# A change to a kernel

A Trainium2 kernel in raw Bass. Each change is traced through the code before it is run; then its result is given, and at the end why.

## The inputs

From the reference program:

~~~python
kernel_name = 'mk_gnn_preln_d2_gnn_r32_8db48f'
~~~

The reference program's inputs, by name, type and shape:

~~~text
x: float32 [625, 512]
src: int32 [10000]
dst: int32 [10000]
edge_type_3: int32 [10000]
node_type_3: int32 [625]
L0_gnn_W_rel: float32 [3, 512, 512]
L0_gnn_b_rel: float32 [3, 512]
L0_gnn_W_self: float32 [3, 512, 512]
L0_gnn_b_self: float32 [3, 512]
L1_gnn_W_qkv: float32 [1536, 512]
L1_gnn_b_qkv: float32 [1536]
L1_gnn_W_ff: float32 [512, 512]
L1_gnn_b_ff: float32 [512]
~~~

## The kernel

This version passes the check below. Parts that the changes do not touch are left out, as marked.

~~~python
from contextlib import ExitStack
import concourse.bass as bass
from concourse import mybir
F32 = mybir.dt.float32
F32R = mybir.dt.float32r
F16 = mybir.dt.float16
F8 = mybir.dt.float8e4
I32 = mybir.dt.int32
ALU = mybir.AluOpType
ACT = mybir.ActivationFunctionType
AX = mybir.AxisListType
P = 128
BIG = 1.0e30
EPS = 1e-5
EXACT16 = 2048
def gnn_kernel(nc, x_d, src_d, dst_d, etype_d, ntype_d, wrel_d, brel_d, wself_d, bself_d,
               wqkv_d, bqkv_d, wff_d, bff_d, out_d):
    N, D = x_d.shape
    E = src_d.shape[0]
    R = wrel_d.shape[0]
    T = wself_d.shape[0]
    DK = 64
    H = D // DK
    KD = D // P
    NT = -(-N // P)
    NP = NT * P
    LAST = N - (NT - 1) * P
    EL = 125
    EC = E // EL
    WIN = 32
    NW = NP // WIN
    G = 6
    HALF = NP // 2
    NWT = R + T
    SCALE = float(DK) ** -0.5
    NS, NPR = 3, 6
    assert (N, D, E, R, T) == (625, 512, 10000, 3, 3) and EC * EL == E
    with ExitStack() as ctx:
        def sb(name, shape, dt):
            return ctx.enter_context(nc.sbuf_tensor(name, shape, dt))
        def sem(name):
            return ctx.enter_context(nc.semaphore(name))
# ... lines 43 to 48 left out
        ybuf = sb("ybuf", [P, 2, D], F32)
        edges_i = sb("edges_i", [EC, 3, EL], I32)
        edge_keys = sb("edge_keys", [P, 2, 96], F32)
        ntype_i = sb("ntype_i", [NT, P], I32)
# ... lines 53 to 58 left out
        bqk = sb("bqk", [P, 2 * KD], F32)
        chunk_mm = sb("chunk_mm", [EC, 2], F32)
        win_iota = sb("win_iota", [NW, 2], F32)
        c_iota = sb("c_iota", [NW, 2, EC], F32)
        cover = sb("cover", [NW, 3, EC], F32)
        win_c = sb("win_c", [NW, 4], F32)
        bounds = sb("bounds", [1, 3, 32], I32)
        bounds_f = sb("bounds_f", [1, 4, 32], F32)
        stats = sb("stats", [P, NT, 6], F32)
# ... lines 68 to 77 left out
        Z_BYTES = 2 * KD * NP * 4
        W_BYTES = 2 * KD * D * 4
        RAW_BYTES = KD * D * 4
        ctx.enter_context(nc.sbuf_tensor("arena", [P, 167936 // 4], F32))
        arena0 = nc.sbuf_base - 167936
        at_byte = {}
        def place(name, offset, shape, dt):
            t = nc.alloc_sbuf_tensor_at(name, shape, dt, offset=arena0 + offset)
            return t
        o_z1, o_z0 = 0, Z_BYTES
# ... lines 88 to 90 left out
        o_ss = o_r4 + 4 * 4 * D * 2 * 4
        hT = place("hT", o_z1, [P, 2, KD, NP], F32R)
        zT = [place("zT_even", o_z0, [P, 2, KD, NP], F32R), place("zT_odd", o_z1, [P, 2, KD, NP], F32R)]
        h2T = place("h2T", o_z1, [P, 2, KD, NP], F32R)
# ... lines 95 to 102 left out
        mcount = place("mcount", o_r4 + 39040, [P, 2, 512], F32)
        edges_f = place("edges_f", o_r4 + 60544, [EC, 2, EL], F32)
        mlog = place("mlog", o_r4 + 43136, [P, 2, 512], F32)
        self_sum = place("self_sum", o_ss, [P, NT, D], F32)
# ... lines 107 to 120 left out
        banks = ctx.enter_context(nc.psum_tensor("banks", [P, 8, 512], F32))
# ... lines 122 to 133 left out
        s_win = sem("s_win")
        s_adj = sem("s_adj")
        s_res = sem("s_res")
        s_var = sem("s_var")
        s_norm0 = sem("s_norm0")
# ... lines 139 to 152 left out
        s_mask = sem("s_mask")
        s_qk = sem("s_qk")
        s_kcp = sem("s_kcp")
        s_kcl = sem("s_kcl")
        s_sc = sem("s_sc")
        s_smax = sem("s_smax")
        s_exp = sem("s_exp")
        s_tr = sem("s_tr")
        s_pta = sem("s_pta")
        s_ptd = sem("s_ptd")
        s_pv = sem("s_pv")
        s_norm = sem("s_norm")
        s_rb = sem("s_rb")
        s_rsb = sem("s_rsb")
        s_msg = sem("s_msg")
        s_mhi = sem("s_mhi")
        s_mlo = sem("s_mlo")
        s_ff = sem("s_ff")
        s_xb = sem("s_xb")
        s_x1 = sem("s_x1")
        s_fin = sem("s_fin")
        s_out = [sem("s_out0"), sem("s_out1")]
        side = {w: [] for w in range(NW)}
        side[1] = [("hT", 0, 0), ("hT", 1, 0)]
        side[2] = [("hT", 2, 0), ("hT", 3, 0)]
        side[3] = [("hT", 4, 0), ("self", 0, 0)]
        for n in range(1, T * NT):
            side[3 + n].append(("self", n // NT, n % NT))
        def z_units(r):
            return [("z", r, dt, half) for dt in range(KD) for half in range(2)]
        schedule = [("cnt", half, 0) for half in range(2)] + z_units(0) + z_units(1)
        for it in range(NT):
            schedule += [("gemm", 0, it), ("m", it, 0), ("m", it, 1)]
        schedule += z_units(2)
        wt_units = [("wt", g, kt) for g in range(3) for kt in range(KD)]
        for it in range(NT):
            schedule += [("gemm", 1, it)] + wt_units[3 * it:3 * it + 3]
        schedule += [("wt", 3, 0), ("wt", 3, 1)]
        for it in range(NT):
            schedule.append(("gemm", 2, it))
            if it >= 2:
                schedule.append(("h2T", it - 2, 0))
            schedule.append(("ln", it))
            if it == 0:
                schedule += [("wt", 3, 2), ("wt", 3, 3)]
        schedule += [("v", 0, 0), ("v", 1, 0), ("h2T", 3, 0), ("v", 2, 0), ("h2T", 4, 0), ("v", 3, 0), ("v", 4, 0)]
        schedule += [("k", a, half) for a in range(KD) for half in range(2)]
        schedule += [("q", a, half) for a in range(KD) for half in range(2)]
        ring = [u for w in range(NW) for u in side[w]] + [u for u in schedule if u[0] not in ("gemm", "ln")]
        number = {u: n for n, u in enumerate(ring)}
        def bank(u):
            return banks[:, 5 + number[u] % 3, :]
        def used_weights(eng, q):
            if q < T:
                eng.wait_ge(s_unit, number[("self", q, NT - 1)] + 1)
            else:
                eng.wait_ge(s_gemm, q - T + 1)
        act_units = [u for u in ring if u[0] in ("hT", "z", "wt", "h2T", "q", "k")]
        act_done = {u: n + 1 for n, u in enumerate(act_units)}
        m_units = [u for u in ring if u[0] == "m"]
        def m_cols(part):
            return (0, 4 * P) if part == 0 else (4 * P, P)
        attention = []
        LAG = 3
        for m in range(NT * H + 8):
            if m < NT * H:
                attention += [("score", m), ("smax", m)]
            if 0 <= m - LAG < NT * H:
                attention.append(("turn", m - LAG))
                attention += [("fill", f) for f in range(NT * NT * H // 4) if (4 * f + 3) // NT == m - LAG]
            if m < NT * H:
                attention.append(("exp", m))
            if m >= 10 and (m - 10) % H == 0 and (m - 10) // H < NT:
                attention.append(("norm", (m - 10) // H))
            if m >= 11 and (m - 11) % H == 0 and (m - 11) // H < NT:
                attention.append(("rb", (m - 11) // H))
            if m >= LAG + 3 and (m - LAG - 3) % 2 == 0 and (m - LAG - 3) // 2 < NT * KD:
                attention.append(("pv", (m - LAG - 3) // 2))
            if m >= LAG + 10 and (m - LAG - 10) % H == 0:
                attention.append(("msg", (m - LAG - 10) // H))
            if m >= LAG + 11 and (m - LAG - 11) % H == 0:
                attention += [("ff", (m - LAG - 11) // H), ("out", (m - LAG - 11) // H)]
        WINDOW_CHUNKS, BOUNDS, EDGE_KEYS, MASKS, BIASES = 6, 9, 10, 14, 16
# ... lines 236 to 265 left out
        def _(pool):
# ... lines 267 to 271 left out
                                    pattern=[[-1, P]], channel_multiplier=1).then_inc(s_fill, 1)
            nc.gpsimd.iota(win_iota[:], [[WIN, 2]], base=0, channel_multiplier=WIN,
                           allow_small_or_imprecise_dtypes=True).then_inc(s_fill, 1)
            nc.gpsimd.iota(c_iota[:, 0, :], [[1, EC]], base=1, channel_multiplier=0,
                           allow_small_or_imprecise_dtypes=True).then_inc(s_fill, 1)
            nc.gpsimd.iota(c_iota[:, 1, :], [[-1, EC]], base=EC, channel_multiplier=0,
                           allow_small_or_imprecise_dtypes=True).then_inc(s_fill, 1)
            nc.gpsimd.memset(edge_keys[:], -1.0).then_inc(s_fill, 1)
            nc.gpsimd.iota(iota[:], [[1, R * NP]], base=0, channel_multiplier=0,
                           allow_small_or_imprecise_dtypes=True).then_inc(s_fill, 1)
            pool.wait_ge(s_fill, 4)
            nc.gpsimd.tensor_copy(ident16[:], ident[:]).then_inc(s_fill, 1)
            nc.gpsimd.memset(sel6[:], 0.0).then_inc(s_fill, 1)
            nc.gpsimd.memset(mask6[:], 0.0).then_inc(s_fill, 1)
            nc.gpsimd.memset(eps_c[:], EPS).then_inc(s_fill, 1)
            pool.wait_ge(s_fill, 11)
            for r in range(R):
                nc.gpsimd.memset(sel6[:, r, r:r + 1], 1.0).then_inc(s_fill, 1)
            def weights_lo(q, kt):
                pool.wait_ge(s_whi, q + 1)
                nc.gpsimd.tensor_tensor(w_hl[q % 2][:, 1, kt], raw[q % 2][:, kt],
                                        w_hl[q % 2][:, 0, kt].bitcast(F32), ALU.subtract).then_inc(s_wlo, 1)
            pieces = {0: [(0, 0), (0, 1)], 1: [(0, 2), (0, 3)]}
            for q, w0 in ((1, 4), (2, 9), (3, 14)):
                for kt in range(KD):
                    pieces[w0 + kt] = [(q, kt)]
            for w in range(NW):
                for q, kt in pieces.get(w, []):
                    weights_lo(q, kt)
                if 10 <= w < 10 + NT:
                    it = w - 10
                    pool.wait_ge(s_h16hi, it + 1)
                    nc.gpsimd.tensor_tensor(h16[:, 1, it, :], in0[:, it, :], h16[:, 0, it, :], ALU.subtract
                                            ).then_inc(s_h16lo, 1)
            for kt in range(KD):
                weights_lo(4, kt)
            for n, u in enumerate(m_units):
                _, it, part = u
                c0, cn = m_cols(part)
                pool.wait_ge(s_ln, n + 1)
                pool.wait_ge(s_ufree, number[u] + 1)
                nc.gpsimd.tensor_tensor(mask_add[:, it, c0:c0 + cn], mask_add[:, it, c0:c0 + cn],
                                        mlog[:, n % 2, 0:cn], ALU.subtract).then_inc(s_mask, 1)
            for kt in range(KD):
                weights_lo(5, kt)
            for it in range(NT):
                pool.wait_ge(s_bias, 80)
                pool.wait_ge(s_y, it + 1)
                nc.gpsimd.tensor_tensor(xs[:, it, :], xs[:, it, :], bff_rows[:], ALU.add).then_inc(s_xb, 1)
            pool.wait_ge(s_xb, NT)
            for a in range(KD):
                pool.wait_ge(s_qk, 4 * (a + 1))
                for hh in range(2):
                    me, other = 64 * hh, 64 - 64 * hh
# ... lines 326 to 336 left out
        def _(act):
# ... lines 338 to 347 left out
            def weights_hi(q):
                act.wait_ge(s_raw[q % 2], 16 * (q // 2 + 1))
                if q >= 2:
                    used_weights(act, q - 2)
                nc.scalar.activation(w_hl[q % 2][:, 0], raw[q % 2][:], ACT.Copy).then_inc(s_whi, 1)
            def standard_deviation(layer, t0, t1, count):
                act.wait_ge(s_var, count)
                nc.scalar.activation(rstd[:, layer, t0:t1, 0], mv[:, layer, t0:t1, 1], ACT.Sqrt,
                                     bias=eps_c[:]).then_inc(s_std, 1)
            def store_window(w):
                act.wait_ge(s_win, w + 1)
                nc.scalar.activation(adjT[:, :, :, w * WIN:(w + 1) * WIN],
                                     banks[:, w % 2, 0:NT * R * WIN].rearrange("p (t r i) -> p t r i", t=NT, r=R),
                                     ACT.Copy).then_inc(s_adj, 1)
            act.wait_ge(s_fill, 16)
            nc.scalar.activation(warm[:, 0:1], eps_c[:], ACT.Sqrt)
# ... lines 364 to 366 left out
            def rows0(it):
                nc.scalar.activation(in0[:, it, :], xs[:, it, :], ACT.Relu, bias=shift0[:, it:it + 1],
                                     scale=rstd[:, 0, it, 1:2]).then_inc(s_y0, 1)
            def h16_hi(it):
                act.wait_ge(s_y0, it + 1)
                nc.scalar.activation(h16[:, 0, it, :], in0[:, it, :], ACT.Copy).then_inc(s_h16hi, 1)
            for it in range(NT):
                rows0(it)
            def unit_part(u):
                kind = u[0]
                if kind not in ("hT", "z", "wt", "h2T", "q", "k"):
                    return
                act.wait_ge(s_unit, number[u] + 1)
                if kind == "hT":
                    it = u[1]
                    ins = nc.scalar.activation(hT[:, 0, :, it * P:(it + 1) * P],
                                               bank(u).rearrange("p (k i) -> p k i", k=KD), ACT.Copy)
                elif kind == "h2T":
                    it = u[1]
                    ins = nc.scalar.activation(h2T[:, 0, :, it * P:(it + 1) * P],
                                               bank(u).rearrange("p (k i) -> p k i", k=KD), ACT.Relu)
                elif kind == "z":
                    _, r, dt, half = u
                    if u == ("z", 0, 0, 0):
                        act.wait_ge(s_h16lo, NT)
                    ins = nc.scalar.activation(zT[r % 2][:, 0, dt, half * HALF:(half + 1) * HALF],
                                               bank(u)[:, 0:HALF], ACT.Copy)
                elif kind == "wt":
                    _, g, kt = u
                    if u == ("wt", 0, 0):
                        act.wait_ge(s_mask, len(m_units))
                    to = wqkvT[:, 0, kt, g * D:(g + 1) * D] if g < 3 else wffT[:, 0, kt, :]
                    ins = nc.scalar.activation(to, bank(u), ACT.Copy)
                else:
                    _, a, half = u
                    n = a if kind == "k" else KD + a
                    if n == 0:
                        act.wait_ge(s_keys, BIASES)
                    if n >= 2:
                        act.wait_ge(s_qk, 4 * (n - 1))
                    ins = nc.scalar.activation(qk_f[:, n % 2, half * HALF:(half + 1) * HALF], bank(u)[:, 0:HALF],
                                               ACT.Identity, bias=bqk[:, n:n + 1],
                                               scale=-SCALE if kind == "q" else 1.0)
                ins.then_inc(s_uhi, 1)
            w_at = {4: 1, 9: 2, 14: 3, 19: 4}
            for w in range(NW):
                if w >= 1:
                    for u in side[w - 1]:
                        unit_part(u)
                store_window(w)
                if w in w_at:
                    weights_hi(w_at[w])
                if 10 <= w < 10 + NT:
                    h16_hi(w - 10)
            n_ln = 0
            for u in schedule:
                if u == ("z", 2, 0, 0):
                    weights_hi(5)
                if u[0] == "m":
                    cn = m_cols(u[2])[1]
                    act.wait_ge(s_mc, n_ln + 1)
                    if n_ln >= 2:
                        act.wait_ge(s_mask, n_ln - 1)
                    nc.scalar.activation(mlog[:, n_ln % 2, 0:cn], mcount[:, n_ln % 2, 0:cn], ACT.Ln
                                         ).then_inc(s_ln, 1)
                    n_ln += 1
                    continue
                if u[0] == "ln":
                    standard_deviation(1, u[1], u[1] + 1, 2 + u[1])
                    if u[1] == NT - 1:
                        nc.scalar.activation(warm[:, 1:2], eps_c[:], ACT.Exp)
                    continue
                if u[0] == "gemm":
                    continue
                unit_part(u)
                if u[0] == "k" and u[2] == 1:
                    a = u[1]
# ... lines 444 to 478 left out
        def _(dve):
            links = [0]
            def chain(ins):
                links[0] += 1
                ins.then_inc(s_chain, 1)
                dve.wait_ge(s_chain, links[0])
# ... lines 485 to 492 left out
            def statistics(layer, it):
                chain(nc.vector.bn_stats(stats[:, it, :], xs[:, it, :]))
                return nc.vector.bn_aggr(mv[:, layer, it, :], stats[:, it, :])
            def normalise(layer, it, to):
                nc.vector.tensor_scalar(to, xs[:, it, :], mv[:, layer, it, 0:1], rstd[:, layer, it, 1:2],
                                        ALU.subtract, ALU.mult).then_inc(s_y, 1)
            dve.wait_ge(s_fill, 8)
            dve.wait_ge(s_prep, 1)
            low = banks[0:NW, 2, 0:EC]
            high = banks[0:NW, 2, EC:2 * EC]
            chain(nc.vector.tensor_scalar(cover[:, 0, :], low, win_iota[:, 1:2], None, ALU.is_lt))
            chain(nc.vector.scalar_tensor_tensor(out=cover[:, 1, :], in0=high, scalar=win_iota[:, 0:1],
# ... lines 505 to 507 left out
            chain(nc.vector.tensor_tensor_reduce(cover[:, 2, :], cover[:, 1, :], c_iota[:, 1, :], 1.0, 0.0,
                                                 ALU.mult, ALU.max, win_c[:, 0:1]))
            chain(nc.vector.tensor_scalar(win_c[:, 0:1], win_c[:, 0:1], -1.0, float(EC), ALU.mult, ALU.add))
            nc.vector.tensor_scalar(win_c[:, 2:3], win_c[:, 0:1], float(EC - 1), None, ALU.min
                                    ).then_inc(s_keys, 1)
            dve.wait_ge(s_x, 32)
            statistics(0, 0)
            dve.wait_ge(s_prep, 2)
            brow = banks[0:1, 3, 0:2 * NW]
            chain(nc.vector.tensor_copy(bounds_f[:, 0:2, 0:NW], brow.rearrange("p (b w) -> p b w", b=2)))
            chain(nc.vector.scalar_tensor_tensor(out=bounds_f[:, 2, 0:NW], in0=bounds_f[:, 0, 0:NW], scalar=1.0,
                                                 in1=bounds_f[:, 1, 0:NW], op0=ALU.add, op1=ALU.max))
            chain(nc.vector.tensor_tensor(bounds_f[:, 3, 0:NW], bounds_f[:, 2, 0:NW], bounds_f[:, 0, 0:NW],
                                          ALU.subtract))
            chain(nc.vector.tensor_reduce(bounds_f[:, 3, 31:32], bounds_f[:, 3, 0:NW], AX.X, ALU.max))
            nc.vector.tensor_copy(bounds[:, 0, 0:NW], bounds_f[:, 0, 0:NW]).then_inc(s_keys, 1)
            nc.vector.tensor_copy(bounds[:, 1, 0:NW], bounds_f[:, 2, 0:NW]).then_inc(s_keys, 1)
            nc.vector.tensor_copy(bounds[:, 2, 0:1], bounds_f[:, 3, 31:32]).then_inc(s_keys, 1)
            dve.wait_ge(s_prep, 3)
            nc.vector.tensor_copy(edge_keys[0:EL, :, 0:EC], banks[0:EL, 4, 0:2 * EC].rearrange("p (k c) -> p k c", k=2)
                                  ).then_inc(s_keys, 1)
            for it in range(1, NT):
                ins = nc.vector.bn_stats(stats[:, it, :], xs[:, it, :])
            links[0] += 1
            ins.then_inc(s_chain, 1)
            dve.wait_ge(s_keys, BOUNDS)
            lo = load_bounds(dve, nc, bounds, 0, NW, EC)
            hi = load_bounds(dve, nc, bounds, 1, NW, EC)
            widest = dve.value_load(bounds[0:1, 2, 0:1], min_val=1, max_val=EC)
            asked = [dve.alloc_register(name=f"asked_dve_{i}") for i in range(2)]
            for par in range(2):
                dve.reg_mov(asked[par], G // 2)
            dve.wait_ge(s_chain, links[0])
            for it in range(1, NT):
                ins = nc.vector.bn_aggr(mv[:, 0, it, :], stats[:, it, :])
            ins.then_inc(s_var, 1)
            def masks():
                for t in range(T):
                    nc.vector.tensor_scalar(type_mask[:, :, t], banks[:, 4, 160:160 + NT], float(t), None,
                                            ALU.is_equal).then_inc(s_keys, 1)
                dve.wait_ge(s_fill, 16)
                dve.wait_ge(s_keys, MASKS - 1)
                nc.vector.tensor_copy(mask6[:, :, R:R + T], type_mask[:]).then_inc(s_keys, 1)
            def biases():
                dve.wait_ge(s_prep, 4)
                nc.vector.tensor_copy(bqk[:, 0:KD], banks[:, 2, 176 + KD:176 + 2 * KD]).then_inc(s_keys, 1)
                nc.vector.tensor_scalar(bqk[:, KD:2 * KD], banks[:, 2, 176:176 + KD], -SCALE, None, ALU.mult
                                        ).then_inc(s_keys, 1)
            def factors0():
                dve.wait_ge(s_std, 1)
                chain(nc.vector.reciprocal(rstd[:, 0, :, 1], rstd[:, 0, :, 0]))
                nc.vector.scalar_tensor_tensor(out=shift0[:], in0=mv[:, 0, :, 0], scalar=-1.0, in1=rstd[:, 0, :, 1],
                                               op0=ALU.mult, op1=ALU.mult).then_inc(s_norm0, 1)
            def hot_group(w, c):
                par = w % 2
                for k in range(G):
                    if k % (G // 2) == 0:
                        dve.wait_ge(s_slot[par], dve.snap(asked[par], min_val=1, max_val=1 << 20))
                        dve.reg_add(asked[par], asked[par], G // 2)
                        g, n = slice(k, k + G // 2), G // 2
                        nc.vector.tensor_tensor(
                            dst_hot[:, par, g].rearrange("p g (r i) -> p g r i", r=R),
                            iota[:, :, w * WIN:(w + 1) * WIN].unsqueeze(1).broadcast_to([P, n, R, WIN]),
                            edge_keys[:, 1, bass.ds(c + k, n)].unsqueeze(2).unsqueeze(3)
                            .broadcast_to([P, n, R, WIN]), ALU.is_equal).then_inc(s_dst[par], n)
                    nc.vector.tensor_scalar(src_hot[:, par, k, :], iota[:, 0, :],
                                            edge_keys[:, 0, bass.ds(c + k, 1)], None, ALU.is_equal
                                            ).then_inc(s_src[par], 1)
            def further_groups(w):
                with dve.If(hi[w] > lo[w] + G):
                    with dve.Fori(lo[w] + G, hi[w], G) as c:
                        hot_group(w, c)
            def residual(w):
                dve.wait_ge(s_adj, w + 1)
                with dve.If(widest > EXACT16 // EL):
                    nc.vector.tensor_tensor(
                        adjT_res[:, :, :, w * WIN:(w + 1) * WIN],
                        banks[:, w % 2, 0:NT * R * WIN].rearrange("p (t r i) -> p t r i", t=NT, r=R),
                        adjT[:, :, :, w * WIN:(w + 1) * WIN], ALU.subtract, saturate=False)
                nc.vector.engine_nop().then_inc(s_res, 1)
            def unit_part(u):
                kind = u[0]
                b = bank(u)
                dve.wait_ge(s_unit, number[u] + 1)
                if u in act_done:
                    dve.wait_ge(s_uhi, act_done[u])
                if kind in ("hT", "h2T"):
                    it = u[1]
                    to = hT if kind == "hT" else h2T
                    nc.vector.scalar_tensor_tensor(
                        out=to[:, 1, :, it * P:(it + 1) * P], in0=b.rearrange("p (k i) -> p k i", k=KD), scalar=0.0,
                        in1=to[:, 0, :, it * P:(it + 1) * P].bitcast(F32), op0=ALU.max, op1=ALU.subtract
                    ).then_inc(s_ufree, 1)
                elif kind == "self":
                    _, t, it = u
                    m = type_mask[:, it, t:t + 1]
                    if t == 0:
                        nc.vector.tensor_scalar(self_sum[:, it, :], b, m, None, ALU.mult).then_inc(s_ufree, 1)
                    else:
                        dve.wait_ge(s_ufree, number[("self", t - 1, it)] + 1)
                        nc.vector.scalar_tensor_tensor(out=self_sum[:, it, :], in0=b, scalar=m,
                                                       in1=self_sum[:, it, :], op0=ALU.mult, op1=ALU.add
                                                       ).then_inc(s_ufree, 1)
                elif kind == "cnt":
                    half = u[1]
                    nc.vector.tensor_copy(cnt6[:, half * HALF:(half + 1) * HALF], b[0:R + T, 0:HALF]
                                          ).then_inc(s_ufree, 1)
                elif kind == "z":
                    _, r, dt, half = u
                    cols = slice(half * HALF, (half + 1) * HALF)
                    nc.vector.tensor_tensor(zT[r % 2][:, 1, dt, cols], b[:, 0:HALF],
                                            zT[r % 2][:, 0, dt, cols].bitcast(F32), ALU.subtract
                                            ).then_inc(s_ufree, 1)
                elif kind == "wt":
                    _, g, kt = u
                    to = (lambda part: wqkvT[:, part, kt, g * D:(g + 1) * D]) if g < 3 else \
                         (lambda part: wffT[:, part, kt, :])
                    nc.vector.tensor_tensor(to(1), b, to(0).bitcast(F32), ALU.subtract).then_inc(s_ufree, 1)
                elif kind == "m":
                    _, it, part = u
                    n = m_units.index(u)
                    c0, cn = m_cols(part)
                    if n >= 2:
                        dve.wait_ge(s_ln, n - 1)
                    nc.vector.tensor_scalar(mcount[:, n % 2, 0:cn], b[:, 0:cn], 1.0, None, ALU.max
                                            ).then_inc(s_mc, 1)
                    nc.vector.tensor_scalar(mask_add[:, it, c0:c0 + cn], b[:, 0:cn], 0.0, BIG,
                                            ALU.is_equal, ALU.mult).then_inc(s_ufree, 1)
                elif kind == "v":
                    jt = u[1]
                    dve.wait_ge(s_bias, 80)
                    nc.vector.tensor_tensor(v_sb[:, jt, :], b, bv_rows[:], ALU.add).then_inc(s_ufree, 1)
                elif kind == "q":
                    nc.vector.engine_nop().then_inc(s_ufree, 1)
                    if u[2] == 1:
                        split_q(u[1])
                else:
                    nc.vector.engine_nop().then_inc(s_ufree, 1)
                    if u[2] == 1:
                        split_k(u[1])
            def split_q(a):
                f = qk_f[:, (KD + a) % 2, :]
                for hh in range(2):
                    me = 64 * hh
                    nc.vector.tensor_copy(q_st[me:me + 64, 2 * a + hh, :], f[me:me + 64]).then_inc(s_qk, 1)
                for hh in range(2):
                    me, other = 64 * hh, 64 - 64 * hh
                    dve.wait_ge(s_qk, 4 * (KD + a) + hh + 1)
                    nc.vector.tensor_tensor(q_st[other:other + 64, 2 * a + hh, :], f[me:me + 64],
                                            q_st[me:me + 64, 2 * a + hh, :].bitcast(F32), ALU.subtract
                                            ).then_inc(s_qk, 1)
            def split_k(a):
                f = qk_f[:, a % 2, :]
                for hh in range(2):
                    me = 64 * hh
                    nc.vector.tensor_copy(k_hi[me:me + 64, 2 * a + hh, :], f[me:me + 64]).then_inc(s_qk, 1)
                for hh in range(2):
                    me = 64 * hh
                    dve.wait_ge(s_qk, 4 * a + hh + 1)
                    nc.vector.tensor_tensor(k_lo[me:me + 64, 2 * a + hh, :], f[me:me + 64],
                                            k_hi[me:me + 64, 2 * a + hh, :].bitcast(F32), ALU.subtract
                                            ).then_inc(s_qk, 1)
            dve.wait_ge(s_keys, EDGE_KEYS)
            dve.wait_ge(s_fill, 9)
            hot_group(0, lo[0])
            factors0()
            hot_group(1, lo[1])
            masks()
            for w in range(NW):
                further_groups(w)
                if w + 2 < NW:
                    hot_group(w + 2, lo[w + 2])
                if w == 2:
                    biases()
                residual(w)
                for u in side[w]:
                    unit_part(u)
            for u in schedule:
                if u[0] == "ln":
                    it = u[1]
                    dve.wait_ge(s_acc, it + 1)
                    chain(nc.vector.tensor_tensor(self_sum[:, it, :], banks[:, it, :], self_sum[:, it, :],
                                                  ALU.add))
                    chain(nc.vector.scalar_tensor_tensor(out=xs[:, it, :], in0=self_sum[:, it, :], scalar=0.0,
                                                         in1=xs[:, it, :], op0=ALU.max, op1=ALU.add))
                    statistics(1, it).then_inc(s_var, 1)
                    dve.wait_ge(s_std, 2 + it)
                    chain(nc.vector.reciprocal(rstd[:, 1, it, 1:2], rstd[:, 1, it, 0:1]))
                    if it >= 2:
                        dve.wait_ge(s_unit, number[("h2T", it - 2, 0)] + 1)
                    normalise(1, it, ybuf[:, it % 2, :])
                elif u[0] != "gemm":
                    unit_part(u)
            for step in attention:
                kind, n = step
# ... lines 703 to 743 left out
        def _(pe):
            mm = nc.tensor.matmul
            PASSES = ((0, 0), (0, 1), (1, 0))
            pe.wait_ge(s_fill, 4)
            pe.wait_ge(s_keys, 2)
            for k in range(2):
                ins = mm(banks[0:NW, 2, k * EC:(k + 1) * EC], chunk_mm[:, k:k + 1].broadcast_to([EC, NW]),
                         ident[0:EC, 0:EC], start=(k == 0), stop=True, skip_group_check=True)
            ins.then_inc(s_prep, 1)
            pe.wait_ge(s_keys, WINDOW_CHUNKS)
            for k, col in enumerate((2, 1)):
                ins = mm(banks[0:1, 3, k * NW:(k + 1) * NW], win_c[:, col:col + 1], ident[0:NW, 0:NW],
                         start=(k == 0), stop=True, skip_group_check=True)
            ins.then_inc(s_prep, 1)
            for k in range(2):
                nc.tensor.transpose(banks[0:EL, 4, k * EC:(k + 1) * EC], edges_f[:, k, :], ident[0:EC, 0:EC])
            nc.tensor.transpose(banks[:, 4, 160:160 + NT], ntype_f[:], ident[0:NT, 0:NT]).then_inc(s_prep, 1)
            pe.wait_ge(s_keys, BOUNDS)
            pe.wait_ge(s_fill, 16)
            lo = load_bounds(pe, nc, bounds, 0, NW, EC)
            hi = load_bounds(pe, nc, bounds, 1, NW, EC)
            widest = pe.value_load(bounds[0:1, 2, 0:1], min_val=1, max_val=EC)
            filled = [pe.alloc_register(name=f"filled_pe_{i}") for i in range(2)]
            for par in range(2):
                pe.sem_inc(s_slot[par], G)
                pe.reg_mov(filled[par], G // 2)
            def turn(w, first):
                par = w % 2
                for k in range(G):
                    if k % (G // 2) == 0:
                        count = pe.snap(filled[par], min_val=1, max_val=1 << 20)
                        pe.wait_ge(s_src[par], count)
                        pe.wait_ge(s_dst[par], count)
                        pe.reg_add(filled[par], filled[par], G // 2)
                    for jt in range(NT):
                        ins = mm(banks[:, w % 2, jt * R * WIN:(jt + 1) * R * WIN],
                                 src_hot[:, par, k, jt * P:(jt + 1) * P], dst_hot[:, par, k, :],
                                 start=(first and k == 0 and jt == 0), stop=True, skip_group_check=True)
                    ins.then_inc(s_slot[par], 1)
            def window(w):
                if w >= 2:
                    pe.wait_ge(s_res, w - 1)
                turn(w, True)
                with pe.If(hi[w] > lo[w] + G):
                    with pe.Fori(lo[w] + G, hi[w], G):
                        turn(w, False)
                mm(banks[:, w % 2, 500:501], ident16[:], ident16[:, 0:1], start=False, stop=True,
                   skip_group_check=True).then_inc(s_win, 1)
            def take_bank(u):
                if number[u] >= 3:
                    pe.wait_ge(s_ufree, number[u] - 2)
            def unit(u):
                kind = u[0]
                take_bank(u)
                b = bank(u)
                if kind in ("hT", "h2T"):
                    it = u[1]
                    if kind == "hT":
                        pe.wait_ge(s_y0, it + 1)
                        rows = in0[:, it, :]
                    else:
                        pe.wait_ge(s_y, it + 1)
                        rows = ybuf[:, it % 2, :]
                    for kt in range(KD):
                        ins = nc.tensor.transpose(b[:, kt * P:(kt + 1) * P], rows[:, kt * P:(kt + 1) * P], ident[:])
                elif kind == "self":
                    _, t, it = u
                    if it == 0:
                        pe.wait_ge(s_wlo, KD * (t + 1))
                    if t == 0:
                        pe.wait_ge(s_ufree, number[("hT", it, 0)] + 1)
                    ins = gemm(b, hT, it, w_hl[t % 2], 0, D)
                elif kind == "cnt":
                    half = u[1]
                    cols = slice(half * HALF, (half + 1) * HALF)
                    if half == 0:
                        pe.wait_ge(s_adj, NW)
                        pe.wait_ge(s_res, NW)
                        pe.wait_ge(s_keys, MASKS)
                        pe.wait_ge(s_fill, 16)
                    for it in range(NT):
                        a, z = max(it * P, half * HALF), min((it + 1) * P, (half + 1) * HALF)
                        if a < z:
                            mm(b[0:R + T, a - half * HALF:z - half * HALF], mask6[:, it, :],
                               ident16[:, a - it * P:z - it * P], start=(a == half * HALF), stop=False,
                               skip_group_check=True)
                    with pe.If(widest > EXACT16 // EL):
                        for r in range(R):
                            for jt in range(NT):
                                mm(b[0:R + T, 0:HALF], sel6[:, r, :], adjT_res[:, jt, r, cols], start=False,
                                   stop=False, skip_group_check=True)
                    for r in range(R):
                        for jt in range(NT):
                            ins = mm(b[0:R + T, 0:HALF], sel6[:, r, :], adjT[:, jt, r, cols], start=False,
                                     stop=(r == R - 1 and jt == NT - 1), skip_group_check=True)
                elif kind == "z":
                    _, r, dt, half = u
                    cols = slice(half * HALF, (half + 1) * HALF)
                    if (r, dt, half) == (0, 0, 0):
                        pe.wait_ge(s_h16lo, NT)
                    feats = slice(dt * P, (dt + 1) * P)
                    pairs = [(p, jt) for jt in range(NT) for p in range(2)]
                    def add(adj, pick, start, stop):
                        for n, (p, jt) in enumerate(pick):
                            ins = mm(b[:, 0:HALF], h16[:, p, jt, feats], adj[:, jt, r, cols],
                                     start=(start and n == 0), stop=(stop and n == len(pick) - 1),
                                     skip_group_check=True)
                        return ins
                    add(adjT, pairs[:-1], True, False)
                    with pe.If(widest > EXACT16 // EL):
                        add(adjT_res, pairs, False, False)
                    ins = add(adjT, pairs[-1:], False, True)
                elif kind == "m":
                    _, it, part = u
                    tiles = range(4) if part == 0 else range(4, NT)
                    items = [(r, jt) for jt in tiles for r in range(R)]
                    def add(adj, pick, start, stop):
                        for n, (r, jt) in enumerate(pick):
                            rows = (jt - tiles[0]) * P
                            ins = mm(b[:, rows:rows + P], adj[:, jt, r, it * P:(it + 1) * P], ident16[:],
                                     start=(start and n == 0), stop=(stop and n == len(pick) - 1),
                                     skip_group_check=True)
                        return ins
                    add(adjT, items[:-1], True, False)
                    with pe.If(widest > EXACT16 // EL):
                        add(adjT_res, items, False, False)
                    ins = add(adjT, items[-1:], False, True)
# ... lines 871 to 877 left out
                elif kind in ("q", "k"):
                    _, a, half = u
                    o = (0 if kind == "q" else D) + a * P
                    if u == ("k", 0, 0):
                        pe.wait_ge(s_ufree, number[("h2T", NT - 1, 0)] + 1)
                    n = 0
                    for kt in range(KD):
                        for pw, ph in PASSES:
                            ins = mm(b[:, 0:HALF], wqkvT[:, pw, kt, o:o + P],
                                     h2T[:, ph, kt, half * HALF:(half + 1) * HALF],
                                     start=(n == 0), stop=(n == 3 * KD - 1))
                            n += 1
# ... lines 890 to 893 left out
            def gemm(to, lhs, it, weights, c0, cn, start=True):
                n = 0
                for kt in range(KD):
                    for pl, pw in PASSES:
                        ins = mm(to, lhs[:, pl, kt, it * P:(it + 1) * P], weights[:, pw, kt, c0:c0 + cn],
                                 start=(start and n == 0), stop=(n == 3 * KD - 1), skip_group_check=True)
                        n += 1
                return ins
            for w in range(NW):
                window(w)
                for u in side[w]:
                    unit(u)
                if w == 1:
                    pe.wait_ge(s_bias, 80)
                    nc.tensor.transpose(banks[:, 2, 176:176 + 3 * KD], bqkv_r[:], ident[0:3 * KD, 0:3 * KD]
                                        ).then_inc(s_prep, 1)
            for u in schedule:
                if u[0] == "ln":
                    continue
# ... lines 913 to 927 left out
            for step in attention:
                kind, n = step
                if kind == "score":
# ... lines 931 to 936 left out
                    if n >= 2:
                        pe.wait_ge(s_smax, n - 1)
                    for half in range(2):
                        cols = slice(half * HALF, (half + 1) * HALF)
                        for p, k in enumerate((k_hi, k_lo)):
                            ins = mm(banks[:, 2 * (n % 2) + half, 0:HALF], q_st[:, h, it * P:(it + 1) * P],
                                     k[:, h, cols], start=(p == 0), stop=(p == 1))
                    ins.then_inc(s_sc, 1)
                elif kind == "turn":
                    pe.wait_ge(s_exp, n + 1)
                    if n == 0:
                        pe.wait_ge(s_ufree, len(ring))
                    for jt in range(NT):
                        s = n * NT + jt
# ... lines 951 to 982 left out
                elif kind == "ff":
# ... lines 984 to 991 left out
                    ins.then_inc(s_ff, 1)
def load_bounds(eng, nc, bounds, row, nw, last):
    _, values = nc.values_load_multi_w_load_instructions(
        bounds[0:1, row, 0:nw], engines=(eng.engine,), min_val=0, max_val=last,
        skip_runtime_bounds_check_because="the vector engine clamped them")
    return values
INPUTS = ["x", "src", "dst", "edge_type_3", "node_type_3", "L0_gnn_W_rel", "L0_gnn_b_rel", "L0_gnn_W_self",
          "L0_gnn_b_self", "L1_gnn_W_qkv", "L1_gnn_b_qkv", "L1_gnn_W_ff", "L1_gnn_b_ff"]
def kernel(**inputs):
# ... lines 1001 to 1005 left out
    for name in INPUTS:
        a = np.ascontiguousarray(inputs[name])
        arrays[f"in_{name}_dram"] = a
        args.append(nc.dram_tensor(f"in_{name}_dram", a.shape, mybir.dt.from_np(a.dtype), kind="ExternalInput").ap())
    shape = inputs["x"].shape
    args.append(nc.dram_tensor("out_0_dram", shape, F32, kind="ExternalOutput").ap())
# ... lines 1012 to 1015 left out
~~~

## The check

Each version is built for the chip and then run in the instruction-level simulator with its race detector on. The run must end, and the outputs must be finite and agree with the reference within bounds. A version can fail by a data race, a semaphore race, a deadlock, NaN or inf, wrong values, a read of memory that it has not written, or a refusal by the build. The simulator fills memory that was never written with NaN and refuses most reads of bytes that still belong to an earlier tile. The race detector takes semaphore waits and drains, with what follows from them, as order. Queue order serves between TensorE's matmuls and transposes, except in the row-tile case below; on another engine it does not order a compute instruction's write after an earlier compute instruction's read, whatever the distance. It also counts as data races, when nothing orders them, two engines on one PSUM bank and 32-partition quadrant, reads included; two matmuls from different row tiles of one tiling mode into one bank and quadrant; and two Pool instructions in which different Q7 cores both read or both write the same 16 partitions, the cores being counted from each operand's start partition. A wait on an engine's compute instruction covers its earlier compute instructions. Most reads of SBUF or PSUM bytes last written under another tensor's name are refused, padding included.

## Change 1, to the kernel above

~~~diff
--- before.py
+++ after.py
@@ -173,14 +173,17 @@
         s_fin = sem("s_fin")
         s_out = [sem("s_out0"), sem("s_out1")]
         side = {w: [] for w in range(NW)}
-        side[1] = [("hT", 0, 0), ("hT", 1, 0)]
-        side[2] = [("hT", 2, 0), ("hT", 3, 0)]
-        side[3] = [("hT", 4, 0), ("self", 0, 0)]
-        for n in range(1, T * NT):
-            side[3 + n].append(("self", n // NT, n % NT))
+        side[0] = [("hT", 0, 0), ("hT", 1, 0)]
+        for it in range(2, NT):
+            side[it - 1].append(("hT", it, 0))
+        for n in range(T * NT):
+            side[1 + n].append(("self", n // NT, n % NT))
+        first_half = [("cnt", 0, 0)] + [("z", 0, dt, 0) for dt in range(KD)]
+        for n, u in enumerate(first_half):
+            side[NW - len(first_half) + n].append(u)
         def z_units(r):
             return [("z", r, dt, half) for dt in range(KD) for half in range(2)]
-        schedule = [("cnt", half, 0) for half in range(2)] + z_units(0) + z_units(1)
+        schedule = [u for u in [("cnt", 1, 0)] + z_units(0) + z_units(1) if u not in first_half]
         for it in range(NT):
             schedule += [("gemm", 0, it), ("m", it, 0), ("m", it, 1)]
         schedule += z_units(2)
@@ -292,14 +295,14 @@
                 nc.gpsimd.tensor_tensor(w_hl[q % 2][:, 1, kt], raw[q % 2][:, kt],
                                         w_hl[q % 2][:, 0, kt].bitcast(F32), ALU.subtract).then_inc(s_wlo, 1)
             pieces = {0: [(0, 0), (0, 1)], 1: [(0, 2), (0, 3)]}
-            for q, w0 in ((1, 4), (2, 9), (3, 14)):
+            for q, w0 in ((1, 2), (2, 6), (3, 11)):
                 for kt in range(KD):
                     pieces[w0 + kt] = [(q, kt)]
             for w in range(NW):
                 for q, kt in pieces.get(w, []):
                     weights_lo(q, kt)
-                if 10 <= w < 10 + NT:
-                    it = w - 10
+                if 8 <= w < 8 + NT:
+                    it = w - 8
                     pool.wait_ge(s_h16hi, it + 1)
                     nc.gpsimd.tensor_tensor(h16[:, 1, it, :], in0[:, it, :], h16[:, 0, it, :], ALU.subtract
                                             ).then_inc(s_h16lo, 1)
@@ -408,7 +411,7 @@
                                                ACT.Identity, bias=bqk[:, n:n + 1],
                                                scale=-SCALE if kind == "q" else 1.0)
                 ins.then_inc(s_uhi, 1)
-            w_at = {4: 1, 9: 2, 14: 3, 19: 4}
+            w_at = {3: 1, 6: 2, 11: 3, 16: 4}
             for w in range(NW):
                 if w >= 1:
                     for u in side[w - 1]:
@@ -416,8 +419,10 @@
                 store_window(w)
                 if w in w_at:
                     weights_hi(w_at[w])
-                if 10 <= w < 10 + NT:
-                    h16_hi(w - 10)
+                if 8 <= w < 8 + NT:
+                    h16_hi(w - 8)
+            for u in side[NW - 1]:
+                unit_part(u)
             n_ln = 0
             for u in schedule:
                 if u == ("z", 2, 0, 0):
@@ -532,8 +537,6 @@
             ins.then_inc(s_chain, 1)
             dve.wait_ge(s_keys, BOUNDS)
             lo = load_bounds(dve, nc, bounds, 0, NW, EC)
-            hi = load_bounds(dve, nc, bounds, 1, NW, EC)
-            widest = dve.value_load(bounds[0:1, 2, 0:1], min_val=1, max_val=EC)
             asked = [dve.alloc_register(name=f"asked_dve_{i}") for i in range(2)]
             for par in range(2):
                 dve.reg_mov(asked[par], G // 2)
@@ -558,9 +561,9 @@
                 chain(nc.vector.reciprocal(rstd[:, 0, :, 1], rstd[:, 0, :, 0]))
                 nc.vector.scalar_tensor_tensor(out=shift0[:], in0=mv[:, 0, :, 0], scalar=-1.0, in1=rstd[:, 0, :, 1],
                                                op0=ALU.mult, op1=ALU.mult).then_inc(s_norm0, 1)
-            def hot_group(w, c):
+            def hot_group(w, c, ks=range(G)):
                 par = w % 2
-                for k in range(G):
+                for k in ks:
                     if k % (G // 2) == 0:
                         dve.wait_ge(s_slot[par], dve.snap(asked[par], min_val=1, max_val=1 << 20))
                         dve.reg_add(asked[par], asked[par], G // 2)
@@ -669,9 +672,12 @@
                                             ).then_inc(s_qk, 1)
             dve.wait_ge(s_keys, EDGE_KEYS)
             dve.wait_ge(s_fill, 9)
-            hot_group(0, lo[0])
+            hot_group(0, lo[0], range(0, G // 2))
             factors0()
+            hot_group(0, lo[0], range(G // 2, G))
             hot_group(1, lo[1])
+            hi = load_bounds(dve, nc, bounds, 1, NW, EC)
+            widest = dve.value_load(bounds[0:1, 2, 0:1], min_val=1, max_val=EC)
             masks()
             for w in range(NW):
                 further_groups(w)
@@ -789,6 +795,9 @@
                         turn(w, False)
                 mm(banks[:, w % 2, 500:501], ident16[:], ident16[:, 0:1], start=False, stop=True,
                    skip_group_check=True).then_inc(s_win, 1)
+            def adjacency_of(half):
+                pe.wait_ge(s_adj, NW // 2 * (half + 1))
+                pe.wait_ge(s_res, NW // 2 * (half + 1))
             def take_bank(u):
                 if number[u] >= 3:
                     pe.wait_ge(s_ufree, number[u] - 2)
@@ -816,9 +825,8 @@
                 elif kind == "cnt":
                     half = u[1]
                     cols = slice(half * HALF, (half + 1) * HALF)
+                    adjacency_of(half)
                     if half == 0:
-                        pe.wait_ge(s_adj, NW)
-                        pe.wait_ge(s_res, NW)
                         pe.wait_ge(s_keys, MASKS)
                         pe.wait_ge(s_fill, 16)
                     for it in range(NT):
@@ -839,6 +847,7 @@
                 elif kind == "z":
                     _, r, dt, half = u
                     cols = slice(half * HALF, (half + 1) * HALF)
+                    adjacency_of(half)
                     if (r, dt, half) == (0, 0, 0):
                         pe.wait_ge(s_h16lo, NT)
                     feats = slice(dt * P, (dt + 1) * P)
~~~

### Trace

1. The diff, in order.
 - `side` and `schedule`: hT and self units move earlier. `cnt` half 0 and the four `("z",0,dt,0)` units join the windows. This touches banks 5 to 7 and `s_unit`, `s_ufree`, `s_uhi`.
 - Pool: the `pieces` starts become 2, 6, 11, and h16 low parts run at w=8..12 (`s_wlo`, `s_h16lo`).
 - ACT: `w_at` becomes {3,6,11,16}, `h16_hi` runs at 8..12, and a new loop covers `side[NW-1]`.
 - DVE: the `hi` and `widest` loads move. `hot_group` gains `ks`, and `factors0` sits between the halves of group 0.
 - PE: `adjacency_of(half)` replaces the full waits on `s_adj` and `s_res` in cnt, and is added to z.

2. Shapes: N=625, so NT=5, NP=640, NW=20, HALF=320, KD=4.
 - side[0]=hT0,hT1; side[1]=hT2,self00; side[2]=hT3,self01; side[3]=hT4,self02; then one self each up to side[14].
 - side[15]=self(2,4),cnt0; side[16..19]=z(0,0..3,0). The highest self index is 1+14=15, and cnt0 starts at 20-5=15.
 - Numbers: hT0 0, hT1 1, hT2 2, self00 3, hT3 4, self01 5, hT4 6, self02 7, self03 8, self04 9, self(2,4) 19, cnt0 20, z 21 to 24, cnt1 25.
 - The filtered `schedule` holds each remaining cnt/z unit once, so no ring number is duplicated.

3. Do all engines walk the ring in one order? PE runs `side[w]` after `window(w)`, and DVE after `residual(w)`. ACT runs `side[w-1]` before `store_window(w)`. The last list would be dropped on ACT, but `for u in side[NW-1]: unit_part(u)` covers z(0,3,0). `act_done` comes from the ring, so `s_uhi` counts match.

4. Bank reuse: `pe.wait_ge(s_ufree, number[u] - 2)`.
 - self00 (3) waits for 1, which is hT0, freed by DVE in its w=0 pass. That pass needs ACT's hT0 copy, made before `store_window(1)`, and PE wrote hT0 before window 1.
 - self01 (5) waits for 3: hT2, DVE pass w=1. hT4 (6) waits for 4: self00, same pass.
 - cnt0 (20) waits for 18, and z000 (21) for 19.
 - With at most two units per list, unit n-3 never lies in the present list, so DVE needs nothing later from PE. No cycle appears.

5. Self units also wait for their hT. self03 needs `number[("hT",3,0)]+1`=5 and self04 needs 7. Both hT units are in side[2] and side[3], before them. For t=1, DVE waits for the t=0 unit five places back.

6. Early hT in side[0] waits `s_y0` 1 and 2. ACT issues `rows0` for all tiles before its window loop. Its statistics chain needs DVE's `factors0`, which now follows k=0..2 of group 0. Those three need `s_slot[0]>=3`; PE gives 6 after BOUNDS, before any unit. The second half waits for 6, also met. `asked` goes 3, 6, 9, as before the split, because k=0 and k=3 both start a half and set `g, n` inside.

7. Are `hi` and `widest` read too early? Their first uses are in `further_groups(0)` and `residual(0)`, after the new loads. `s_keys>=EDGE_KEYS` (10) is past BOUNDS (9), so the `bounds` writes have completed. The nested functions look the names up when called.

8. Weights, as a possible deadlock.
 - `weights_hi(2)` at ACT w=6 waits for self(0,4), in side[5]; PE does side[5] before window 6.
 - `weights_hi(3)` at w=11 needs self(1,4), n=9, side[10].
 - `weights_hi(4)` at w=16 needs self(2,4), side[15]. All three come earlier on PE than the window ACT has just stored.
 - PE's self(1,0) in side[6] needs `s_wlo>=8`: Pool's q1 pieces need only ACT w=3.
 - self(2,0) in side[11] needs 12: Pool's last q2 piece is at w=9, behind the h16 low part of tile 0, which needs ACT w=8.
 - For the w_hl overwrite, self(q-2) on PE waited for Pool's low parts, so ACT's wait on it covers Pool's earlier reads. The raw DMA waits are left out.

9. z000 needs `s_h16lo>=5`. Pool gives the fifth at w=12, after q3 pieces 0 and 1. Those need `s_whi>=4`, which ACT issues at w=11, ahead of `h16_hi(3)`. PE reaches z000 after window 16, and ACT's w=12 pass needs only window 12, so the wait ends.

10. Is the half wait enough? Half 0 reads `adjT[:, jt, r, 0:320]` and the same columns of `adjT_res`. Window w writes columns 32w..32w+31, so windows 0..9 fill 0..319. `s_adj>=10` is incremented only by `store_window`, and `s_res>=10` only by the nop after each residual. Windows 10..19 write 320 and up, disjoint from the reads. cnt1 and the half 1 units wait for 20. The later r=1 and r=2 half 0 units come after cnt1 on the same PE queue.

11. Removing the full wait from cnt half 0 drops cover for what used to happen after every window.
 - gemm into banks 0 and 1, and m units, still follow cnt1, which waits for `s_res` 20.
 - cnt0 and z0 use banks 5 to 7 only, while windows use 0 and 1.
 - ACT and DVE reads of a z bank are ordered by `s_uhi`.

12. What lies under zT_even, written now from ACT w=17 while hot groups go on? The arena gives it bytes 20480..40960. The wait on `s_h16lo` marks in0 as an old owner; its transposes precede z on PE and its last h16 reads are waited for.
 Could src_hot, dst_hot or iota be there as well? Those place lines are left out. Numbers that are printed fit another home: if adjT is 19200 bytes, an 8-bit residual 9600 and h16 10240, they end at r4+39040, mcount's offset. A 16-bit src_hot and dst_hot (17664) plus 16-bit iota (3840) would end at 60544, edges_f's offset. That is inference, yet exact. mcount over src_hot is written only by m units, after all windows.

13. zT_odd over hT: z(1) units follow every self on PE, and ACT waits `s_unit`. The last hT reader, self(2,4), is in side[15]. That closes as a cross-engine wait.

14. PE semantics: window accumulation now alternates with units, but `start` clears only its own bank and quadrants, as the Trainium skill's PSUM page says, and no unit shares a bank with a window. DVE's bias and mask reads of banks 2 and 4 precede residual 20, so cnt1 still protects them.

15. mask6 for cnt0: MASKS=14 is reached in DVE's `masks()`, ahead of the window loop, and `s_fill` 16 is waited for. cnt6 halves are disjoint, and its users in the omitted gemm lines come after cnt1.

16. Weighing: no certain fault was found. The riskiest access is the early zT_even write beside running hot groups. The `s_h16lo` wait closes in0, and the offsets put the hot tiles elsewhere. The half adjacency reads close by `adjacency_of`. The forecast is a pass, with the remaining doubt on omitted placements.

Verdict before the run: it passes the check (chance of passing: 86 in 100).

### Result

The version passed the check.

## Why change 1 passed

A near version read memory that it had not written, or went out of bounds:

~~~text
RuntimeError: Attempt to read data for sbuf tensor zT_even_50 (id: 43) accessed memory that's potentially conflicting with
  - in0_67 (line 85, 
~~~

From that version to this one:

~~~diff
--- before.py
+++ after.py
@@ -422,4 +422,6 @@
                 if 8 <= w < 8 + NT:
                     h16_hi(w - 8)
+            for u in side[NW - 1]:
+                unit_part(u)
             n_ln = 0
             for u in schedule:
~~~

The easy break is the last window's list. Five units starting at `side[NW - len(first_half) + n]` put `("z", 0, 3, 0)` in `side[19]`. ACT handles `side[w - 1]` inside its window loop, so it reaches only `side[18]` there, and the new `schedule` excludes that unit. The added `for u in side[NW - 1]:` with `unit_part(u)` is ACT's only visit to it.

The near version lacks just those two lines. By the code, ACT then goes on to z(0,0,1), number 26. PE may compute it once `s_ufree` is 24, that is, before z(0,3,0), number 24, is freed. ACT's increment for z(0,0,1) brings `s_uhi` to the value `act_done` gives z(0,3,0). DVE's wait passes, and its subtract reads `zT[r % 2][:, 0, dt, cols]`, which ACT never filled. Those bytes still belong to `in0`, matching the message's `zT_even` against `in0`; the DVE subtract is the likely reader, since the message does not name the instruction.

The deciding rule comes from the check and the message: most reads of SBUF or PSUM bytes last written under another name are refused. The code supplies the miscounted unit.

On a chip. No chip run of this version is shown, and a pass in the simulator leaves that open.

The trace in hindsight. The forecast was right. Step 3 decided it: it saw that the last list "would be dropped on ACT" and quoted the loop that covers it; the near run confirms that need. Step 16 ranked another access as riskiest, the early `zT_even` write.

Step 5 is false in "the unit five places back": self(1,0) is number 10 and self(0,0) is number 3, seven back. The wait uses `number[("self", t - 1, it)] + 1`, so the order still holds.

Step 12 rested on left-out `place` lines; its sums (39040, and 21504 more to 60544) recount, and the pass supports no harmful overlap without proving the layout. The near message shows that `in0` lies under part of `zT_even`. Step 8's raw DMA waits are left out too.

To carry over. When units move into per-window lists that one engine drains a window late, check that this engine also drains the last list. A count-based wait can otherwise be met by a later unit's increment, and the reader takes bytes that the skipped unit never wrote.
